# A change to a kernel

A Trainium2 kernel in raw Bass. Each change is traced through the code before it is run; then its result is given, and at the end why.

## The inputs

From the reference program:

~~~python
kernel_name = 'mk_flamingo_gated_d4_seqx_r4_1de105'
~~~

The reference program's inputs, by name, type and shape:

~~~text
x: float32 [16, 128, 256]
ctx_1024: float32 [16, 128, 256]
mask_Bx1xSxS2_ff1: float32 [16, 1, 128, 128]
g_xattn: float32 [4]
g_ffn: float32 [4]
L0_ffn_w_q: float32 [256, 512]
L0_ffn_w_k: float32 [256, 512]
L0_ffn_w_gate: float32 [256, 64]
L0_ffn_value_experts: float32 [8, 8, 256, 64]
L0_ffn_output_experts: float32 [8, 8, 64, 256]
L1_ffn_weight_q: int8 [256, 256]
L1_ffn_weight_scale: float32 [256]
L1_ffn_bias: float32 [256]
L2_xattn_Wq: float32 [256, 256]
L2_xattn_bq: float32 [256]
L2_xattn_Wk: float32 [256, 256]
L2_xattn_bk: float32 [256]
L2_xattn_Wv: float32 [256, 256]
L2_xattn_bv: float32 [256]
L2_xattn_Wp: float32 [256, 256]
L2_xattn_bp: float32 [256]
L2_xattn_r_w_bias: float32 [1, 1, 16, 16]
L2_xattn_r_r_bias: float32 [1, 1, 16, 16]
L2_xattn_Wo: float32 [256, 256]
L2_xattn_bo: float32 [256]
L2_ffn_U1: float32 [256, 64]
L2_ffn_V1: float32 [64, 1024]
L2_ffn_b1: float32 [1024]
L2_ffn_U2: float32 [1024, 64]
L2_ffn_V2: float32 [64, 256]
L2_ffn_b2: float32 [256]
L3_xattn_Wq: float32 [256, 256]
L3_xattn_bq: float32 [256]
L3_xattn_Wk: float32 [256, 256]
L3_xattn_bk: float32 [256]
L3_xattn_Wv: float32 [256, 256]
L3_xattn_bv: float32 [256]
L3_xattn_Wo: float32 [256, 256]
L3_xattn_bo: float32 [256]
L3_ffn_router: float32 [256, 8]
L3_ffn_experts_gate: float32 [8, 256, 128]
L3_ffn_experts_up: float32 [8, 256, 128]
L3_ffn_experts_down: float32 [8, 128, 256]
L3_ffn_shared_gate: float32 [256, 256]
L3_ffn_shared_up: float32 [256, 256]
L3_ffn_shared_down: float32 [256, 256]
~~~

## The kernel

This version passes the check below. Parts that the changes do not touch are left out, as marked.

~~~python
from contextlib import ExitStack
import math
import numpy as np
import concourse.bass as bass
from concourse import mybir
ALU = mybir.AluOpType
ACT = mybir.ActivationFunctionType
AX = mybir.AxisListType
F32 = mybir.dt.float32
F32R = mybir.dt.float32r
BF16 = mybir.dt.bfloat16
I32 = mybir.dt.int32
I8 = mybir.dt.int8
B = 16
S = 128
D = 256
DT = D // 128
H = 16
# ... lines 19 to 21 left out
def retention_tables():
# ... lines 23 to 26 left out
    scale = (base[None, :] ** (pos / f(512.0))[:, None]).astype(f)
# ... lines 28 to 47 left out
def after(n):
    return n + PRIME
def loads(n, parity, transfers=1):
    return after(n * (8 * transfers) + (16 - 8 * parity) * transfers)
def stores(n, parity):
    return after(n * 8 + (-8 * parity))
# ... lines 54 to 58 left out
def in_three_phases(engine, step):
    step(-1, 1, middle=False, tail=False)
    step(0, 0, tail=False)
    with engine.Fori(0, (B - 4) // 2) as i:
        step(i * 2 + 1, 1)
        step(i * 2 + 2, 0)
    step(B - 3, 1)
    step(B - 2, 0, ahead=False)
    step(B - 1, 1, ahead=False, front=False)
    step(B, 0, ahead=False, front=False, middle=False)
def in_four_phases(engine, step, chunk=lambda b, expert, kind: None):
    step(-1, 1, middle=False, tail=False, end=False)
    step(0, 0, tail=False, end=False)
    chunk(0, 0, 0)
    step(1, 1, end=False)
# ... lines 74 to 87 left out
    step(B, 0, ahead=False, front=False, middle=False)
    step(B + 1, 1, ahead=False, front=False, middle=False, tail=False)
def in_two_phases(engine, step):
    step(-1, 1, main=False)
    with engine.Fori(0, (B - 2) // 2) as i:
        step(i * 2, 0)
        step(i * 2 + 1, 1)
    step(B - 2, 0)
    step(B - 1, 1, front=False)
# ... lines 97 to 122 left out
class LayerNorm:
    def __init__(self, k, ctx, name):
        nc = k.nc
        self.k = k
        sb = lambda n, s: ctx.enter_context(nc.sbuf_tensor(f"{name}_{n}", s, F32))
        sem = lambda n: k.semaphore(ctx, f"{name}_{n}")
# ... lines 129 to 133 left out
    def statistics(self, dve, b, x):
        dve.bn_stats(self.stats[:, :], x).then_inc(self.stats_ready, 1)
        dve.wait_ge(self.stats_ready, after(b + 1))
        dve.memset(self.pace[:, :], 0.0)
        dve.bn_aggr(self.mv[:, :], self.stats[:, :]).then_inc(self.mv_ready, 1)
    def inverse_root(self, pool, b):
        pool.wait_ge(self.mv_ready, after(b + 1))
        pool.tensor_tensor(self.ve[:, :], self.mv[:, 1:2], self.k.eps[:, :], ALU.add).then_inc(self.ve_ready, 1)
        pool.wait_ge(self.ve_ready, after(b + 1))
        pool.tensor_tensor(self.rstd[:, :], self.ve[:, :], self.k.minus_half[:, :],
                           ALU.pow).then_inc(self.rstd_ready, 1)
    def normalize(self, dve, b, x):
        dve.wait_ge(self.rstd_ready, after(b + 1))
        return dve.tensor_scalar(self.xn[:, :], x, self.mv[:, 0:1], self.rstd[:, :],
                                 ALU.subtract, ALU.mult).then_inc(self.xn_ready, 1)
def stage_retention(k, x_in, x_out, next_weights):
    nc = k.nc
    with ExitStack() as ctx:
        sb = lambda n, s, t=F32: ctx.enter_context(nc.sbuf_tensor("ret_" + n, s, t))
        ps = lambda n, s, t=F32: ctx.enter_context(nc.psum_tensor("ret_" + n, s, t))
        sem = lambda n: k.semaphore(ctx, "ret_" + n)
# ... lines 155 to 161 left out
        ln = LayerNorm(k, ctx, "ret_ln")
# ... lines 163 to 165 left out
        qT = sb("qT", [128, DT, S])
# ... lines 167 to 171 left out
        xo = [sb(f"xo{u}", [128, D]) for u in range(2)]
# ... lines 173 to 199 left out
                def step(b, u, ahead=True, front=True, middle=True, tail=True, end=True):
                    nu = 1 - u
                    if ahead and (not isinstance(b, int) or b + 3 < B):
                        sp.wait_ge(xs_r, after(b + 2))
                        load_x(b + 3, nu)
                        sp.wait_ge(kT_r, after(b + 2))
                        load_transposed(b + 3, nu)
                    if end:
                        sp.wait_ge(xo_r, after(b - 1))
                        sp.dma_start(x_out[b - 2], xo[u][:, :]).then_inc(out_s[u], 16)
                        if not isinstance(b, int) or b < B:
                            load_residual(b, u)
                    if tail and (not isinstance(b, int) or b + 1 < B):
                        sp.wait_ge(pair_r, after(b))
                        load_context(b + 1, nu)
# ... lines 215 to 229 left out
                def step(b, u, ahead=True, front=True, middle=True, tail=True, end=True):
                    nu = 1 - u
                    if ahead:
                        ln.inverse_root(pool, b + 2)
                    if front:
                        pool.wait_ge(cT_loaded[nu], loads(b + 1, nu))
                        pool.wait_ge(kT_r, after(b + 1))
                        pool.tensor_tensor(k_parts[:, :, :, :], cT[nu][:, :, :, :],
                                           k_rot[:, :, :, :].to_broadcast([128, 2, DT, S]), ALU.mult).then_inc(kp_r, 1)
                        pool.wait_ge(kp_r, after(b + 2))
                        pool.wait_ge(scps_r, after(b * 4))
                        pool.tensor_tensor(kT[nu][:, :, :], k_parts[:, 0], k_parts[:, 1], ALU.add).then_inc(kT_r, 1)
# ... lines 242 to 294 left out
                def step(b, u, ahead=True, front=True, middle=True, tail=True, end=True):
                    if front:
                        act.wait_ge(qT_r, after(b + 2))
                        act.wait_ge(scps_r, after(b * 4 + 4))
                        for par in range(2):
                            last = act.activation(qz[:, :, par, :], qT[:, :, :], ACT.Copy, scale=k.pair_mask[:, par:par + 1])
                        last.then_inc(qz_r, 1)
                    if tail:
                        act.wait_ge(pair_r, after(b))
                        act.wait_ge(oT_r, after(b - 1))
                        act.activation(o_even[:, :, :], pair_out[:, :, 0, :], ACT.Copy, scale=k.pair_mask[:, 0:1]).then_inc(even_r, 1)
# ... lines 306 to 365 left out
class SwitchWeights:
    LOADED = 16 * 5
    def __init__(self, k, ctx):
        sb = lambda n, s, t=F32: ctx.enter_context(k.nc.sbuf_tensor("moa_" + n, s, t))
# ... lines 370 to 376 left out
    def load(self, engine):
        for tile, name in ((self.wg, "w_gate"), (self.wq, "w_q"), (self.wk, "w_k")):
            engine.dma_start(tile[:, :, :], self.ins["L0_ffn_" + name].rearrange("(t p) n -> p t n", p=128)).then_inc(self.loaded, 16)
        engine.dma_start(self.causal[:, :], self.ins["c_causal"]).then_inc(self.loaded, 16)
        engine.dma_start(self.rank[:, :, :], self.ins["c_rank"]).then_inc(self.loaded, 16)
# ... lines 382 to 390 left out
def stage_switch_attention(k, x_in, x_out, weights, chosen):
    nc = k.nc
    TOP = 17.33
    with ExitStack() as ctx:
        sb = lambda n, s, t=F32: ctx.enter_context(nc.sbuf_tensor("moa_" + n, s, t))
        ps = lambda n, s, t=F32: ctx.enter_context(nc.psum_tensor("moa_" + n, s, t))
        sem = lambda n: k.semaphore(ctx, "moa_" + n)
        x = [sb(f"x{u}", [128, D]) for u in range(2)]
        xo = [sb(f"xo{u}", [128, D]) for u in range(2)]
# ... lines 400 to 402 left out
        identb = sb("identb", [128, 128], BF16)
        ln = LayerNorm(k, ctx, "moa_ln")
# ... lines 405 to 407 left out
        qT, kT = sb("qT", [128, 4, S]), sb("kT", [128, 4, S])
# ... lines 409 to 424 left out
        t_ps = ps("t_ps", [128, 512])
# ... lines 426 to 431 left out
        x_stored = [sem(f"x_stored{u}") for u in range(2)]
# ... lines 433 to 442 left out
        oe_ready, out_done, xo_ready = map(sem, ("oe_ready", "out_done", "xo_ready"))
        with nc.Block() as block:
            @block.sync
            def _(sp):
                def load(b, u):
                    sp.dma_start(x[u][:, :], x_in[b]).then_inc(x_loaded[u], 16)
# ... lines 449 to 488 left out
            def _(dve):
                def statistics(n, v):
                    dve.wait_ge(x_loaded[v], loads(n, v))
                    ln.statistics(dve, n, x[v][:, :])
                def normalize(n, v):
                    dve.wait_ge(xT_ps, after(n))
                    ln.normalize(dve, n, x[v][:, :])
# ... lines 496 to 622 left out
            def _(pe):
# ... lines 624 to 700 left out
                in_two_phases(pe, step)
BIG = 1.0e30
def stage_distances(k, x_in, dist, later_weights):
    nc = k.nc
    TINY = 1.0e-30
    with ExitStack() as ctx:
        sb = lambda n, s, t=F32: ctx.enter_context(nc.sbuf_tensor("dist_" + n, s, t))
        ps = lambda n, s, t=F32: ctx.enter_context(nc.psum_tensor("dist_" + n, s, t))
        sem = lambda n: k.semaphore(ctx, "dist_" + n)
# ... lines 710 to 712 left out
        ln = LayerNorm(k, ctx, "dist_ln")
# ... lines 714 to 718 left out
        t_ps = ps("t_ps", [128, 512])
        ab_ps, bb_ps = ps("ab_ps", [128, 512]), ps("bb_ps", [128, 512])
        x_loaded, c_loaded, d_stored = ([sem(f"{n}{u}") for u in range(2)] for n in ("x_loaded", "c_loaded", "d_stored"))
        ones_set, xT_ps, yT_ready, aa_ready, products, square, root_ready, newton, d_ready = map(sem, (
            "ones_set", "xT_ps", "yT_ready", "aa_ready", "products", "square", "root_ready", "newton", "d_ready"))
        with nc.Block() as block:
            @block.sync
            def _(sp):
# ... lines 727 to 731 left out
                def step(b, u, ahead=True, front=True, middle=True, tail=True):
                    nu = 1 - u
                    if ahead and (not isinstance(b, int) or b + 3 < B):
                        sp.wait_ge(ln.xn_ready, after(b + 2))
                        load_x(b + 3, nu)
                        sp.wait_ge(products, after(b + 2))
                        load_context(b + 3, nu)
                    if tail:
                        sp.wait_ge(d_ready, after(b))
                        sp.dma_start(dist[b - 1], d[nu][:, :]).then_inc(d_stored[nu], 16)
# ... lines 742 to 744 left out
                in_three_phases(sp, step)
# ... lines 746 to 748 left out
            def _(pool):
                k.prime(pool)
                pool.memset(ones[:, :], 1.0).then_inc(ones_set, 1)
                with pool.Fori(0, B) as b:
                    ln.inverse_root(pool, b)
            @block.vector
            def _(dve):
                def statistics(n, v):
                    dve.wait_ge(x_loaded[v], loads(n, v))
                    ln.statistics(dve, n, x[v][:, :])
                def normalize(n, v):
                    dve.wait_ge(xT_ps, after(n))
                    ln.normalize(dve, n, x[v][:, :])
                def step(b, u, ahead=True, front=True, middle=True, tail=True):
                    nu = 1 - u
                    if ahead:
                        statistics(b + 2, u)
                    if middle:
                        dve.wait_ge(products, after(b + 1))
                        dve.wait_ge(aa_ready, after(b + 1))
                        dve.tensor_scalar(norms[:, :], bb_ps[:, 0:S], aa[:, u:u + 1], None, ALU.add).then_inc(square, 1)
# ... lines 770 to 772 left out
                    if middle:
                        dve.wait_ge(square, after(b * 3 + 1))
                        dve.scalar_tensor_tensor(raw[:, :], ab_ps[:, 0:S], -2.0, norms[:, :], ALU.mult, ALU.add).then_inc(square, 1)
                    if tail:
                        dve.wait_ge(newton, after(b * 3 - 2))
                        dve.reciprocal(safe[:, :], floor[:, :]).then_inc(newton, 1)
                    if ahead:
                        normalize(b + 2, u)
                    if tail:
                        dve.wait_ge(newton, after(b * 3 - 1))
                        dve.tensor_tensor(quot[:, :], d2[:, :], safe[:, :], ALU.mult).then_inc(newton, 1)
                        dve.wait_ge(newton, after(b * 3))
                        dve.wait_ge(d_stored[nu], stores(b - 1, nu))
                        dve.tensor_tensor(d[nu][:, :], quot[:, :], root[:, :], ALU.add).then_inc(d_ready, 1)
# ... lines 787 to 790 left out
                statistics(0, 0)
                normalize(0, 0)
                in_three_phases(dve, step)
            @block.scalar
            def _(act):
                later_weights.load(act)
                def step(b, u, ahead=True, front=True, middle=True, tail=True):
                    nu = 1 - u
                    if front:
                        act.wait_ge(c_loaded[nu], loads(b + 1, nu, 2))
                        act.wait_ge(square, after(b * 3))
                        act.wait_ge(aa_ready, after(b + 1))
                        act.activation(csq[:, :], c[nu][:, :], ACT.Square, accum_out=aa[:, nu:nu + 1]).then_inc(aa_ready, 1)
                        act.wait_ge(products, after(b + 1))
                        act.wait_ge(xT_ps, after(b + 2))
                        act.activation(yT[:, :, :], t_ps[:, 0:D].rearrange("p (t s) -> p t s", s=S), ACT.Copy)
                        act.activation(y2T[:, :, :], t_ps[:, 0:D].rearrange("p (t s) -> p t s", s=S), ACT.Square).then_inc(yT_ready, 1)
                    if middle:
                        act.wait_ge(square, after(b * 3 + 3))
                        act.wait_ge(d_ready, after(b))
                        act.activation(root[:, :], d2[:, :], ACT.Sqrt).then_inc(root_ready, 1)
                in_three_phases(act, step)
            @block.tensor
            def _(pe):
                def step(b, u, ahead=True, front=True, middle=True, tail=True):
                    nu = 1 - u
                    if front:
                        pe.wait_ge(ln.xn_ready, after(b + 2))
                        pe.wait_ge(yT_ready, after(b + 1))
                        for t in range(DT):
                            last = pe.transpose(t_ps[:, 128 * t:128 * t + 128], ln.xn[:, 128 * t:128 * t + 128], k.ident[:, :])
                        last.then_inc(xT_ps, 1)
                        pe.wait_ge(c_loaded[nu], loads(b + 1, nu, 2))
# ... lines 824 to 831 left out
                in_three_phases(pe, step)
def stage_warp(k, dist, costs, steps, path):
    nc = k.nc
    with ExitStack() as ctx:
        sb = lambda n, s, t=F32: ctx.enter_context(nc.sbuf_tensor("warp_" + n, s, t))
        ps = lambda n, s, t=F32: ctx.enter_context(nc.psum_tensor("warp_" + n, s, t))
        sem = lambda n: k.semaphore(ctx, "warp_" + n)
# ... lines 839 to 841 left out
        t_ps = ps("t_ps", [128, 512])
        dist_in, big_set, zero_set, row_min, row_ready, costs_out = map(sem, ("dist_in", "big_set", "zero_set", "row_min", "row_ready", "costs_out"))
        tables_in, bulk, steps_out, steps_in, entry_ready, entry_T, onehot_ready = map(sem, (
            "tables_in", "bulk", "steps_out", "steps_in", "entry_ready", "entry_T", "onehot_ready"))
        with ExitStack() as forward:
# ... lines 847 to 852 left out
            with nc.Block() as block:
# ... lines 854 to 870 left out
                def _(dve):
# ... lines 872 to 874 left out
                    dve.tensor_tensor_scan(rr[:, 0, 1:W], dd[:, 0, :], zeros[:, :], 0.0, ALU.add, ALU.add).then_inc(row_ready, 1)
                    def row(i, j):
# ... lines 877 to 880 left out
                        dve.tensor_tensor_scan(rr[:, i, 1:W], low[j][:, :],
                                               dd[:, i, :], BIG, ALU.min, ALU.add).then_inc(row_ready, 1)
                    for i in range(1, S):
                        row(i, i % 2)
        with ExitStack() as bulk_ctx:
# ... lines 886 to 894 left out
            with nc.Block() as block:
# ... lines 896 to 907 left out
                def _(dve):
# ... lines 909 to 919 left out
                    dve.tensor_tensor(diag[:, :, :], low[:, :, :], stay[:, :, :], ALU.mult).then_inc(bulk, 1)
                    dve.wait_ge(bulk, after(6))
                    dve.tensor_tensor_scan(nxt[:, :], go_left[:, 0:B * S], diag[:, :, :].rearrange("p b j -> p (b j)"), 0.0,
                                           ALU.mult, ALU.add).then_inc(bulk, 1)
# ... lines 924 to 926 left out
                    def lookup(n):
                        dve.wait_ge(entry_ready, after(n))
                        dve.scalar_tensor_tensor(hit[:, :], iota_row, entry[0:B, S - n:S - n + 1], chase[:, S - n, :],
                                                 ALU.is_equal, ALU.mult,
                                                 accum_out=entry[0:B, S - n - 1:S - n]).then_inc(entry_ready, 1)
                    for n in range(1, S):
                        lookup(n)
                    dve.wait_ge(entry_T, after(1))
                    dve.wait_ge(steps_out, after(16))
                    dve.tensor_tensor(low[:, :, :], iota_b, t_ps[:, 0:B].unsqueeze(2).to_broadcast([128, B, S]), ALU.is_equal).then_inc(bulk, 1)
                    dve.wait_ge(bulk, after(8))
                    dve.tensor_tensor_scan(nxt[:, ::-1], go_left[:, 1:B * S + 1][:, ::-1],
                                           low[:, :, :].rearrange("p b j -> p (b j)")[:, ::-1], 0.0, ALU.mult, ALU.add).then_inc(bulk, 1)
                @block.tensor
                def _(pe):
                    pe.wait_ge(entry_ready, after(S))
                    pe.transpose(t_ps[:, 0:128], entry[:, :], k.ident[:, :]).then_inc(entry_T, 1)
def stage_align_int8(k, x_in, path, x_out, later_weights):
    nc = k.nc
    ROUND = 1.5 * 2.0 ** 23
    QMAX, QMIN, QEPS = 127.0, -128.0, 1e-6
    with ExitStack() as ctx:
        sb = lambda n, s, t=F32: ctx.enter_context(nc.sbuf_tensor("int8_" + n, s, t))
        ps = lambda n, s, t=F32: ctx.enter_context(nc.psum_tensor("int8_" + n, s, t))
        sem = lambda n: k.semaphore(ctx, "int8_" + n)
        x = [sb(f"x{u}", [128, D]) for u in range(2)]
        c = [sb(f"c{u}", [128, D]) for u in range(2)]
        p = [sb(f"p{u}", [128, S]) for u in range(2)]
# ... lines 955 to 972 stand in the diff
                def load(n, v):
# ... lines 974 to 984 stand in the diff
                sp.dma_start(w8[:, :, :], k.ins["w_int8T"].rearrange("(t p) n -> p t n", p=128)).then_inc(weights_in, 16)
# ... lines 986 to 1070 stand in the diff
    n = D // 2
    inv = np.exp(np.arange(n, dtype=f) * f(-math.log(10000.0) / (n - 1))).astype(f)
    st = (pos[:, None] * inv[None, :]).astype(f)
    return np.ascontiguousarray(np.concatenate([np.sin(st), np.cos(st)], axis=-1).astype(f).T)
class AttentionWeights:
    def __init__(self, k, ctx, layer, relative):
        sb = lambda n, s: ctx.enter_context(k.nc.sbuf_tensor(f"{layer}_{n}", s, F32))
        self.ins, self.layer, self.relative = k.ins, layer, relative
        self.nc = k.nc
        self.loaded = k.nc.alloc_semaphore(f"{layer}_weights_loaded")
        self.LOADED = 16 * (13 if relative else 8)
        self.wq, self.wk, self.wv, self.wo = (sb(n, [128, DT, D]) for n in ("wq", "wk", "wv", "wo"))
        self.bq, self.bk = sb("bq", [128, DT]), sb("bk", [128, DT])
        self.bv, self.bo = sb("bv", [128, D]), sb("bo", [128, D])
        if relative:
            self.wp, self.sinT, self.bp = sb("wp", [128, DT, D]), sb("sinT", [128, DT, S]), sb("bp", [128, DT])
            self.rw, self.rr = sb("rw", [128, DT]), sb("rr", [128, DT])
    def load(self, engine):
        w = lambda n: self.ins[f"{self.layer}_xattn_{n}"]
        column = lambda a: a.rearrange("(t p) -> p t", p=128)
        row = lambda a: a.rearrange("(a n) -> a n", a=1).to_broadcast([128, D])
        for tile, name in ((self.wq, "Wq"), (self.wk, "Wk"), (self.wv, "Wv"), (self.wo, "Wo")):
            engine.dma_start(tile[:, :, :], w(name).rearrange("(t p) n -> p t n", p=128)).then_inc(self.loaded, 16)
        with self.nc.allow_non_contiguous_dma(reason="small bias columns"):
# ... lines 1095 to 1105 left out
def stage_attention(k, x_in, x_out, layer, gate, relative, weights, bounce=None):
# ... lines 1107 to 1113 left out
    with ExitStack() as ctx:
        sb = lambda n, s, t=F32: ctx.enter_context(nc.sbuf_tensor(f"{layer}_{n}", s, t))
        ps = lambda n, s, t=F32: ctx.enter_context(nc.psum_tensor(f"{layer}_{n}", s, t))
        sem = lambda n: k.semaphore(ctx, f"{layer}_{n}")
# ... lines 1118 to 1120 left out
        xo = [sb(f"xo{u}", [128, D]) for u in range(2)]
        wq, wk, wv, wo = weights.wq, weights.wk, weights.wv, weights.wo
        bq, bk, bv, bo = weights.bq, weights.bk, weights.bv, weights.bo
        ln = LayerNorm(k, ctx, f"{layer}_ln")
        xnT = sb("xnT", [128, DT, S])
        qT = sb("qT", [128, DT, S])
# ... lines 1127 to 1134 left out
        if relative:
# ... lines 1136 to 1140 left out
            shifted = sb("shifted", [128, H, S])
# ... lines 1142 to 1146 left out
        a_ps = ps("a_ps", [128, 512])
        b_ps = ps("b_ps", [128, 512])
        if relative:
            xT_at, oT_at, v_at, out_at = b_ps[:, 0:D], b_ps[:, D:2 * D], a_ps[:, 0:D], b_ps[:, 0:D]
        else:
            xT_at, oT_at, v_at, out_at = a_ps[:, 0:D], a_ps[:, 0:D], b_ps[:, 0:D], b_ps[:, 0:D]
        r_ps = [ps(f"r_ps{j}", [128, 4, S]) for j in range(2)]
        s_ps = [ps(f"s_ps{j}", [128, 4, S]) for j in range(4)]
# ... lines 1155 to 1160 left out
        x_loaded, res_loaded, cT_loaded, x_stored = map(parity, ("x_loaded", "res_loaded", "cT_loaded", "x_stored"))
        setup, pe_ps = sem("setup"), sem("pe_ps")
        xT_ps, xT_ready, qk_done, v_done, q_ready, k_ready, v_ready, res_ready = map(sem, (
            "xT_ps", "xT_ready", "qk_done", "v_done", "q_ready", "k_ready", "v_ready", "res_ready"))
        k_ready_act = sem("k_ready_act")
        s_done, max_ready, prob_ready, pT_ps, pT_ready, pT_ready_act = map(sem, (
            "s_done", "max_ready", "prob_ready", "pT_ps", "pT_ready", "pT_ready_act"))
        pv_done, rt_ready, norm_ready, oT_ps, oT_ready, out_done, xo_ready = map(sem, (
            "pv_done", "rt_ready", "norm_ready", "oT_ps", "oT_ready", "out_done", "xo_ready"))
        if relative:
# ... lines 1171 to 1173 left out
            rel_done, rel_out, mask_ready, att_ready, masked_ready, added = map(sem, (
                "rel_done", "rel_out", "mask_ready", "att_ready", "masked_ready", "added"))
        n_setup = 10 if relative else 4
        with nc.Block() as block:
            @block.sync
            def _(sp):
# ... lines 1180 to 1199 left out
                def read_group(b, u, r):
                    group = bounce[u][4 * r * PLANE:4 * (r + 1) * PLANE]
                    sp.wait_ge(rel_written[r], after(b * 16 + 48))
                    sp.dma_start(shifted[:, 4 * r:4 * r + 4, :],
                                 group.rearrange("(i n) -> i n", i=4)[:, S:S + S * S].rearrange(
                                     "i (s j) -> s i j", s=S)).then_inc(rel_read[r], 16)
                def step(b, u, ahead=True, front=True, middle=True, tail=True):
                    nu = 1 - u
                    more = not isinstance(b, int) or -2 < b < B - 3
                    b_less = not isinstance(b, int) or b + 2 < B
                    if tail:
                        sp.wait_ge(xo_ready, after(b))
                        sp.dma_start(x_out[b - 1], xo[nu][:, :]).then_inc(x_stored[nu], 16)
                        if not isinstance(b, int) or b + 1 < B:
# ... lines 1214 to 1232 left out
                in_three_phases(sp, step)
                for u in range(2):
                    sp.wait_ge(x_stored[u], after(16 * B // 2))
            @block.gpsimd
            def _(pool):
                def bias_residual(n, v_):
                    pool.wait_ge(res_loaded[v_], loads(n, v_))
                    pool.tensor_tensor(res[v_][:, :], res[v_][:, :], gbo[:, :], ALU.add).then_inc(res_ready, 1)
                def step(b, u, ahead=True, front=True, middle=True, tail=True):
                    def add_mask(g):
                        heads = slice(4 * g, 4 * g + 4)
                        pool.wait_ge(masked_ready, after(b * 4 + (g + 1)))
                        pool.tensor_tensor(att[:, heads, :], masked[:, heads, :], mask_add[:, :].unsqueeze(1).to_broadcast([128, 4, S]),
                                           ALU.add).then_inc(added, 1)
                    if ahead:
                        ln.inverse_root(pool, b + 2)
                    if middle and relative:
                        for g in range(4):
                            add_mask(g)
                        bias_residual(b, u)
                    if tail and not relative:
                        bias_residual(b - 1, 1 - u)
                k.prime(pool)
                pool.memset(v[:, :, :, :], 1.0).then_inc(setup, 1)
                if relative:
                    pool.memset(rel[:, :, :], 0.0).then_inc(setup, 1)
                step(-2, 0, front=False, middle=False, tail=False)
                pool.wait_ge(setup, after(n_setup))
                in_three_phases(pool, step)
            @block.vector
            def _(dve):
                def statistics(n, v_):
                    dve.wait_ge(x_loaded[v_], loads(n, v_))
                    ln.statistics(dve, n, x[v_][:, :])
                def normalize(n, v_):
                    dve.wait_ge(xT_ps, after(n))
                    ln.normalize(dve, n, x[v_][:, :])
                def keys(n):
                    dve.wait_ge(k_ready_act, after(n + 1))
                    dve.wait_ge(s_done, after(n * 4))
                    for t in range(DT):
                        last = dve.tensor_scalar(kz[:, t, 0, :], a_ps[:, D + t * S:D + t * S + S], bk[:, t:t + 1],
                                                 k.pair_mask[:, 0:1], ALU.add, ALU.mult)
                    last.then_inc(k_ready, 1)
                def values(n, v_):
                    dve.wait_ge(v_done, after(n + 1))
                    dve.wait_ge(pv_done, after(n - 1))
                    dve.tensor_tensor(heads_of(v[:, v_, :, :])[:, :, :, 0:HD], by_half(v_at), by_half(bv[:, :]),
                                      ALU.add).then_inc(v_ready, 1)
                def over_sums(n):
                    dve.wait_ge(pv_done, after(n + 1))
                    dve.reciprocal(rtotal[:, :].rearrange("p (f h) -> p f h", f=2), heads_out[:, :, :, HD]).then_inc(rt_ready, 1)
                    dve.wait_ge(rt_ready, after(n + 1))
                    dve.wait_ge(oT_ps, after(n))
                    dve.tensor_tensor(by_half(o_norm[:, :]), heads_out[:, :, :, 0:HD],
                                      rtotal[:, :].rearrange("p (f h) -> p f h", f=2).unsqueeze(3).to_broadcast([128, 2, HALF, HD]),
                                      ALU.mult).then_inc(norm_ready, 1)
                def result(n, v_):
                    dve.wait_ge(out_done, after(n + 1))
                    dve.wait_ge(res_ready, after(n + 1))
                    dve.wait_ge(x_stored[v_], stores(n, v_))
                    dve.scalar_tensor_tensor(xo[v_][:, :], out_at, k.gates[:, gate:gate + 1], res[v_][:, :],
                                             ALU.mult, ALU.add).then_inc(xo_ready, 1)
# ... lines 1296 to 1299 left out
                def step_relative(b, u, ahead=True, front=True, middle=True, tail=True):
                    nu = 1 - u
                    def add_relative(r):
# ... lines 1303 to 1305 left out
                        dve.tensor_tensor(att[:, 4 * r:4 * r + 4, :], s_ps[r][:, :, :],
                                          shifted[:, 4 * r:4 * r + 4, :], ALU.add).then_inc(att_ready, 1)
                    def times_mask(g):
# ... lines 1309 to 1311 left out
                        dve.tensor_tensor(masked[:, heads, :], att[:, heads, :], mask[u][:, :].unsqueeze(1).to_broadcast([128, 4, S]),
                                          ALU.mult).then_inc(masked_ready, 1)
# ... lines 1314 to 1317 left out
                    if ahead:
                        statistics(b + 2, u)
                    if tail:
                        maxima(b - 1, 3)
                    if middle:
                        dve.wait_ge(mask_loaded[u], loads(b, u))
# ... lines 1324 to 1406 left out
            def _(act):
# ... lines 1408 to 1430 left out
                def copy_odd_keys(n):
                    act.wait_ge(qk_done, after(n + 1))
                    act.wait_ge(s_done, after(n * 4))
                    for t in range(DT):
                        last = act.activation(kz[:, t, 1, :], a_ps[:, D + t * S:D + t * S + S], ACT.Identity,
                                              bias=k_bias[:, t:t + 1], scale=k.pair_mask[:, 1:2])
# ... lines 1437 to 1657 left out
class LowRankWeights:
    LOADED = 16 * 6
    def __init__(self, k, ctx):
        sb = lambda n, s: ctx.enter_context(k.nc.sbuf_tensor("lr_" + n, s, F32))
# ... lines 1662 to 1665 left out
    def load(self, engine):
        row = lambda a: a.rearrange("(a n) -> a n", a=1)
        engine.dma_start(self.u1[:, :, :], self.ins["L2_ffn_U1"].rearrange("(t p) n -> p t n", p=128)).then_inc(self.loaded, 16)
        engine.dma_start(self.u2[:, :, :], self.ins["L2_ffn_U2"].rearrange("(t p) n -> p t n", p=128)).then_inc(self.loaded, 16)
        engine.dma_start(self.v1[0:RANK, :], self.ins["L2_ffn_V1"]).then_inc(self.loaded, 16)
        engine.dma_start(self.v1[RANK:RANK + 1, :], row(self.ins["L2_ffn_b1"])).then_inc(self.loaded, 16)
        engine.dma_start(self.v2[0:RANK, :], self.ins["L2_ffn_V2"]).then_inc(self.loaded, 16)
        engine.dma_start(self.v2[RANK:RANK + 1, :], row(self.ins["L2_ffn_b2"])).then_inc(self.loaded, 16)
def stage_low_rank_ffn(k, x_in, x_out, weights):
    nc = k.nc
    FT = FF // 128
    with ExitStack() as ctx:
        sb = lambda n, s, t=F32: ctx.enter_context(nc.sbuf_tensor("lr_" + n, s, t))
        ps = lambda n, s, t=F32: ctx.enter_context(nc.psum_tensor("lr_" + n, s, t))
        sem = lambda n: k.semaphore(ctx, "lr_" + n)
        x = [sb(f"x{u}", [128, D]) for u in range(2)]
        xo = [sb(f"xo{u}", [128, D]) for u in range(2)]
        res = [sb(f"res{u}", [128, D]) for u in range(2)]
        u1, v1, u2, v2 = weights.u1, weights.v1, weights.u2, weights.v2
        ln = LayerNorm(k, ctx, "lr_ln")
# ... lines 1686 to 1688 left out
        t_ps, p_ps, q_ps, o_ps = (ps(n, [128, 512]) for n in ("t_ps", "p_ps", "q_ps", "o_ps"))
        h_ps = [ps(f"h_ps{j}", [128, 4, S]) for j in range(2)]
        x_loaded, res_loaded, x_stored = ([sem(f"{n}{u}") for u in range(2)] for n in ("x_loaded", "res_loaded", "x_stored"))
        ones_set, xT_ps, xT_ready, p_done, p_ready, h_done, h_ready, q_done, q_ready, out_done, xo_ready = map(sem, (
# ... lines 1693 to 1705 left out
                def step(b, u, ahead=True, front=True, middle=True, tail=True):
                    nu = 1 - u
                    more = not isinstance(b, int) or b + 3 < B
                    if ahead and more:
                        sp.wait_ge(ln.xn_ready, after(b + 2))
                        load_x(b + 3, nu)
                    if tail:
                        sp.wait_ge(xo_ready, after(b))
                        sp.dma_start(x_out[b - 1], xo[nu][:, :]).then_inc(x_stored[nu], 16)
                        if not isinstance(b, int) or b + 1 < B:
                            load_residual(b + 1, nu)
# ... lines 1717 to 1806 left out
class MixtureWeights:
    LOADED = 16 * 9
    def __init__(self, k, ctx):
        sb = lambda n, s: ctx.enter_context(k.nc.sbuf_tensor("mix_" + n, s, F32))
# ... lines 1811 to 1816 left out
    def load(self, engine):
        w = lambda n: self.ins["L3_ffn_" + n]
        engine.dma_start(self.router[:, :, :], w("router").rearrange("(t p) n -> p t n", p=128)).then_inc(self.loaded, 16)
        for t in range(DT):
            rows = slice(128 * t, 128 * t + 128)
            engine.dma_start(self.gate[:, t, :, :], w("experts_gate")[:, rows, :].rearrange("e p n -> p e n")).then_inc(self.loaded, 16)
            engine.dma_start(self.up[:, t, :, :], w("experts_up")[:, rows, :].rearrange("e p n -> p e n")).then_inc(self.loaded, 16)
        engine.dma_start(self.sgate[:, :, :], w("shared_gate").rearrange("(t p) n -> p t n", p=128)).then_inc(self.loaded, 16)
        engine.dma_start(self.sup[:, :, :], w("shared_up").rearrange("(t p) n -> p t n", p=128)).then_inc(self.loaded, 16)
        engine.dma_start(self.down[:, 0:E, :], w("experts_down").rearrange("e p n -> p e n")).then_inc(self.loaded, 16)
        engine.dma_start(self.down[:, E:NT, :], w("shared_down").rearrange("(t p) n -> p t n", p=128)).then_inc(self.loaded, 16)
def stage_mixture_ffn(k, x_in, x_out, weights):
    nc = k.nc
    with ExitStack() as ctx:
        sb = lambda n, s, t=F32: ctx.enter_context(nc.sbuf_tensor("mix_" + n, s, t))
        ps = lambda n, s, t=F32: ctx.enter_context(nc.psum_tensor("mix_" + n, s, t))
        sem = lambda n: k.semaphore(ctx, "mix_" + n)
        x = [sb(f"x{u}", [128, D]) for u in range(2)]
        xo = [sb(f"xo{u}", [128, D]) for u in range(2)]
# ... lines 1836 to 1838 left out
        ln = LayerNorm(k, ctx, "mix_ln")
# ... lines 1840 to 1851 left out
        t_ps, o_ps = ps("t_ps", [128, 512]), ps("o_ps", [128, 512])
# ... lines 1853 to 1856 left out
        in_loaded = [sem(f"in_loaded{u}") for u in range(2)]
        x_stored = [sem(f"x_stored{u}") for u in range(2)]
        consts, xT_ps, xT_ready, xT_lo_ready, logits, rstep, zs_ready, ez_ready, gu_done, act_ready, hid_ready = map(sem, (
            "consts", "xT_ps", "xT_ready", "xT_lo_ready", "logits", "rstep", "zs_ready", "ez_ready", "gu_done", "act_ready", "hid_ready"))
        hT_ps, hT_hi_ready, hT_lo_ready, out_done, xo_ready = map(sem, ("hT_ps", "hT_hi_ready", "hT_lo_ready", "out_done", "xo_ready"))
# ... lines 1862 to 1865 left out
        with nc.Block() as block:
            @block.sync
            def _(sp):
                def load(b, u):
                    sp.dma_start(x[u][:, :], x_in[b]).then_inc(in_loaded[u], 16)
# ... lines 1871 to 1903 left out
            def _(dve):
                def statistics(n, v):
                    dve.wait_ge(in_loaded[v], loads(n, v))
                    ln.statistics(dve, n, x[v][:, :])
                def normalize(n, v):
                    dve.wait_ge(xT_ps, after(n))
                    ln.normalize(dve, n, x[v][:, :])
# ... lines 1911 to 2056 left out
def build(nc, ins, out):
    k = Kernel(nc, ins, out)
    with ExitStack() as ctx:
        sb = lambda n, s, t=F32: ctx.enter_context(nc.sbuf_tensor(n, s, t))
        sem = lambda n: ctx.enter_context(nc.semaphore(n))
        k.ident = sb("ident", [128, 128])
# ... lines 2063 to 2065 left out
        k.gates = sb("gates", [128, 8])
# ... lines 2067 to 2133 left out
    arrays.update(c_q_rot=q_rot, c_k_rot=k_rot, c_decay=decay, c_ident=_np.eye(128, dtype=_np.float32),
                  c_pair_mask=pair_masks())
# ... lines 2136 to 2150 left out
~~~

## The check

Each version is built for the chip and then run in the instruction-level simulator with its race detector on. The run must end, and the outputs must be finite and agree with the reference within bounds. A version can fail by a data race, a semaphore race, a deadlock, NaN or inf, wrong values, a read of memory that it has not written, or a refusal by the build. The simulator fills memory that was never written with NaN and refuses most reads of bytes that still belong to an earlier tile.

## Change 1, to the kernel above

~~~diff
--- before.py
+++ after.py
@@ -955,18 +955,21 @@
         xo = [sb(f"xo{u}", [128, D]) for u in range(2)]
         w8, w = sb("w8", [128, DT, D // 4], I32), sb("w", [128, DT, D], BF16)
         w_scale, bias = sb("w_scale", [128, D]), sb("bias", [128, D])
-        identb = sb("identb", [128, 128], BF16)
+        scaled_weight, gated_bias = sb("scaled_weight", [128, D]), sb("gated_bias", [128, D])
+        minus_round = sb("minus_round", [128, 1])
         ln = LayerNorm(k, ctx, "int8_ln")
         xa = sb("xa", [128, 2, D])
-        amax, scale, inv = sb("amax", [128, 1]), sb("scale", [128, 1]), sb("inv", [128, 1])
-        shifted, q = sb("shifted", [128, D]), sb("q", [128, D], BF16)
+        xab = sb("xab", [128, 2, D])
+        amax, scale, inv = sb("amax", [128, 1]), sb("scale", [128, 2]), sb("inv", [128, 1])
+        shifted, clipped = sb("shifted", [128, D]), sb("clipped", [128, D])
         qT = sb("qT", [128, DT, S], BF16)
-        scaled, biased = sb("scaled", [128, D]), sb("biased", [128, D])
-        e_ps, t_ps, a_ps = ps("e_ps", [128, 512]), ps("t_ps", [128, 1024], BF16), ps("a_ps", [128, 512])
+        scaled = sb("scaled", [128, 2, D])
+        e_ps, t_ps, a_ps = ps("e_ps", [128, 512]), ps("t_ps", [128, 512]), ps("a_ps", [128, 512])
         in_loaded = [sem(f"in_loaded{u}") for u in range(2)]
         x_stored = [sem(f"x_stored{u}") for u in range(2)]
-        weights_in, weights_cast, expanded, xa_ready, step_done, qT_ps, qT_ready, acc_done, out_step, xo_ready = map(sem, (
-            "weights_in", "weights_cast", "expanded", "xa_ready", "step_done", "qT_ps", "qT_ready", "acc_done", "out_step", "xo_ready"))
+        weights_in, weights_cast, expanded, xa_ready, step_done, qT_ps, qT_ready, acc_done, scaled_ready, xo_ready = map(sem, (
+            "weights_in", "weights_cast", "expanded", "xa_ready", "step_done", "qT_ps", "qT_ready", "acc_done", "scaled_ready", "xo_ready"))
+        xab_ready, setup = sem("xab_ready"), sem("setup")
         with nc.Block() as block:
             @block.sync
             def _(sp):
@@ -974,11 +977,11 @@
                     sp.dma_start(x[v][:, :], x_in[n]).then_inc(in_loaded[v], 16)
                     sp.dma_start(c[v][:, :], k.ins["ctx_1024"][n]).then_inc(in_loaded[v], 16)
                     sp.dma_start(p[v][:, :], path[:, bass.ds(n, 1), :].rearrange("i a j -> i (a j)")).then_inc(in_loaded[v], 16)
-                def step(b, u, front=True, main=True):
-                    if main:
-                        if not isinstance(b, int) or b + 2 < B:
-                            sp.wait_ge(xa_ready, after(b + 1))
-                            load(b + 2, u)
+                def step(b, u, ahead=True, front=True, middle=True, tail=True):
+                    if ahead and (not isinstance(b, int) or -2 < b < B - 3):
+                        sp.wait_ge(xa_ready, after(b + 2))
+                        load(b + 3, 1 - u)
+                    if middle:
                         sp.wait_ge(xo_ready, after(b + 1))
                         sp.dma_start(x_out[b], xo[u][:, :]).then_inc(x_stored[u], 16)
                 load(0, 0)
@@ -986,85 +989,104 @@
                 sp.dma_start(w_scale[:, :], k.ins["L1_ffn_weight_scale"].rearrange("(a n) -> a n", a=1).to_broadcast([128, D])).then_inc(weights_in, 16)
                 sp.dma_start(bias[:, :], k.ins["L1_ffn_bias"].rearrange("(a n) -> a n", a=1).to_broadcast([128, D])).then_inc(weights_in, 16)
                 load(1, 1)
-                in_two_phases(sp, step)
+                in_three_phases(sp, step)
                 for u in range(2):
                     sp.wait_ge(x_stored[u], after(16 * B // 2))
             @block.gpsimd
             def _(pool):
                 k.prime(pool)
-                pool.tensor_copy(identb[:, :], k.ident[:, :]).then_inc(weights_cast, 1)
+                pool.memset(minus_round[:, :], -ROUND).then_inc(setup, 1)
                 pool.wait_ge(weights_in, after(48))
                 pool.tensor_copy(w[:, :, :], w8[:, :, :].bitcast(I8)).then_inc(weights_cast, 1)
-                with pool.Fori(0, B) as b:
-                    ln.inverse_root(pool, b)
+                def step(b, u, ahead=True, front=True, middle=True, tail=True):
+                    if ahead:
+                        ln.inverse_root(pool, b + 2)
+                    if middle:
+                        pool.wait_ge(xab_ready, after(b + 1))
+                        pool.wait_ge(scaled_ready, after(b + 1))
+                        pool.wait_ge(x_stored[u], stores(b, u))
+                        pool.tensor_tensor(xo[u][:, :], scaled[:, u, :], xab[:, u, :], ALU.add).then_inc(xo_ready, 1)
+                    if ahead:
+                        pool.wait_ge(xa_ready, after(b + 3))
+                        pool.wait_ge(xo_ready, after(b + 1))
+                        pool.tensor_tensor(xab[:, u, :], xa[:, u, :], gated_bias[:, :], ALU.add).then_inc(xab_ready, 1)
+                pool.wait_ge(setup, after(3))
+                step(-2, 0, front=False, middle=False, tail=False)
+                in_three_phases(pool, step)
             @block.scalar
             def _(act):
                 for w_later in later_weights:
                     w_later.load(act)
+                act.wait_ge(setup, after(3))
+                def step(b, u, ahead=True, front=True, middle=True, tail=True):
+                    if front:
+                        act.wait_ge(qT_ps, after(b + 2))
+                        act.wait_ge(acc_done, after(b + 1))
+                        act.activation(qT[:, :, :], t_ps[:, 0:D].rearrange("p (t s) -> p t s", s=S), ACT.Identity,
+                                       bias=minus_round[:, :]).then_inc(qT_ready, 1)
+                in_three_phases(act, step)
             @block.vector
             def _(dve):
-                def step(b, u, front=True, main=True):
+                def step(b, u, ahead=True, front=True, middle=True, tail=True):
                     nu = 1 - u
                     n = b + 1
                     if front:
-                        dve.wait_ge(in_loaded[nu], loads(n, nu, 3))
-                        dve.wait_ge(expanded, after(n + 1))
-                        dve.wait_ge(xo_ready, after(n - 1))
-                        dve.scalar_tensor_tensor(xa[:, nu, :], e_ps[:, 0:D], k.gates[:, 1:2], x[nu][:, :],
+                        ln.normalize(dve, n, xa[:, nu, :])
+                    if ahead:
+                        dve.wait_ge(in_loaded[u], loads(b + 2, u, 3))
+                        dve.wait_ge(expanded, after(b + 3))
+                        dve.wait_ge(xab_ready, after(b + 1))
+                        dve.scalar_tensor_tensor(xa[:, u, :], e_ps[:, 0:D], k.gates[:, 1:2], x[u][:, :],
                                                  ALU.mult, ALU.add).then_inc(xa_ready, 1)
-                        dve.wait_ge(xa_ready, after(n + 1))
-                        ln.statistics(dve, n, xa[:, nu, :])
-                    if main:
-                        dve.wait_ge(qT_ps, after(b + 1))
-                        dve.wait_ge(acc_done, after(b))
-                        dve.tensor_scalar(qT[:, :, :], t_ps[:, 0:D].rearrange("p (t s) -> p t s", s=S), QMIN, None, ALU.max).then_inc(qT_ready, 1)
-                        dve.wait_ge(acc_done, after(b + 1))
-                        dve.scalar_tensor_tensor(scaled[:, :], a_ps[:, 0:D], scale[:, :], w_scale[:, :], ALU.mult, ALU.mult).then_inc(out_step, 1)
-                        dve.wait_ge(out_step, after(b * 2 + 1))
-                        dve.tensor_tensor(biased[:, :], scaled[:, :], bias[:, :], ALU.add).then_inc(out_step, 1)
-                        dve.wait_ge(out_step, after(b * 2 + 2))
-                        dve.wait_ge(x_stored[u], stores(b, u))
-                        dve.scalar_tensor_tensor(xo[u][:, :], biased[:, :], k.gates[:, 5:6], xa[:, u, :], ALU.mult, ALU.add).then_inc(xo_ready, 1)
-                    if front:
-                        ln.normalize(dve, n, xa[:, nu, :])
+                    if front:
                         dve.wait_ge(ln.xn_ready, after(n + 1))
                         dve.tensor_reduce(amax[:, :], ln.xn[:, :], AX.X, ALU.max, apply_absolute_value=True).then_inc(step_done, 1)
+                    if ahead:
+                        dve.wait_ge(xa_ready, after(b + 3))
+                        ln.statistics(dve, b + 2, xa[:, u, :])
+                    if front:
                         dve.wait_ge(step_done, after(n * 5 + 1))
-                        dve.wait_ge(out_step, after(n * 2))
-                        dve.tensor_scalar(scale[:, :], amax[:, :], QEPS, 1.0 / QMAX, ALU.max, ALU.mult).then_inc(step_done, 1)
+                        dve.tensor_scalar(scale[:, nu:nu + 1], amax[:, :], QEPS, 1.0 / QMAX, ALU.max, ALU.mult).then_inc(step_done, 1)
+                    if middle:
+                        dve.wait_ge(acc_done, after(b + 1))
+                        dve.wait_ge(xo_ready, after(b - 1))
+                        dve.scalar_tensor_tensor(scaled[:, u, :], a_ps[:, 0:D], scale[:, u:u + 1], scaled_weight[:, :],
+                                                 ALU.mult, ALU.mult).then_inc(scaled_ready, 1)
+                    if front:
                         dve.wait_ge(step_done, after(n * 5 + 2))
-                        dve.reciprocal(inv[:, :], scale[:, :]).then_inc(step_done, 1)
+                        dve.reciprocal(inv[:, :], scale[:, nu:nu + 1]).then_inc(step_done, 1)
                         dve.wait_ge(step_done, after(n * 5 + 3))
                         dve.tensor_scalar(shifted[:, :], ln.xn[:, :], inv[:, :], ROUND, ALU.mult, ALU.add).then_inc(step_done, 1)
                         dve.wait_ge(step_done, after(n * 5 + 4))
                         dve.wait_ge(qT_ps, after(n))
-                        dve.tensor_scalar(q[:, :], shifted[:, :], -ROUND, QMAX, ALU.add, ALU.min).then_inc(step_done, 1)
-                        if not main:
-                            dve.wait_ge(weights_in, after(48))
-                in_two_phases(dve, step)
+                        dve.tensor_scalar(clipped[:, :], shifted[:, :], ROUND + QMIN, ROUND + QMAX, ALU.max, ALU.min).then_inc(step_done, 1)
+                dve.wait_ge(weights_in, after(48))
+                dve.tensor_scalar(scaled_weight[:, :], w_scale[:, :], k.gates[:, 5:6], None, ALU.mult).then_inc(setup, 1)
+                dve.tensor_scalar(gated_bias[:, :], bias[:, :], k.gates[:, 5:6], None, ALU.mult).then_inc(setup, 1)
+                step(-2, 0, front=False, middle=False, tail=False)
+                in_three_phases(dve, step)
             @block.tensor
             def _(pe):
-                def step(b, u, front=True, main=True):
+                def step(b, u, ahead=True, front=True, middle=True, tail=True):
                     nu = 1 - u
-                    if front:
-                        pe.wait_ge(in_loaded[nu], loads(b + 1, nu, 3))
-                        pe.wait_ge(xa_ready, after(b + 1))
-                        pe.matmul(e_ps[:, 0:D], p[nu][:, :], c[nu][:, :], start=True, stop=True).then_inc(expanded, 1)
-                        if not main:
-                            pe.wait_ge(weights_cast, after(2))
-                    if main:
-                        pe.wait_ge(step_done, after(b * 5 + 5))
-                        pe.wait_ge(qT_ready, after(b))
+                    if ahead:
+                        pe.wait_ge(in_loaded[u], loads(b + 2, u, 3))
+                        pe.wait_ge(xa_ready, after(b + 2))
+                        pe.matmul(e_ps[:, 0:D], p[u][:, :], c[u][:, :], start=True, stop=True).then_inc(expanded, 1)
+                    if front:
+                        pe.wait_ge(step_done, after(b * 5 + 10))
+                        pe.wait_ge(qT_ready, after(b + 1))
                         for t in range(DT):
-                            last = pe.transpose(t_ps[:, 128 * t:128 * t + 128], q[:, 128 * t:128 * t + 128], identb[:, :])
+                            last = pe.transpose(t_ps[:, 128 * t:128 * t + 128], clipped[:, 128 * t:128 * t + 128], k.ident[:, :])
                         last.then_inc(qT_ps, 1)
-                    if main:
-                        pe.wait_ge(qT_ready, after(b + 1))
-                        pe.wait_ge(out_step, after(b * 2))
+                        pe.wait_ge(qT_ready, after(b + 2))
+                        pe.wait_ge(scaled_ready, after(b + 1))
                         for t in range(DT):
                             last = pe.matmul(a_ps[:, 0:D], qT[:, t, :], w[:, t, :], start=(t == 0), stop=(t == DT - 1))
                         last.then_inc(acc_done, 1)
-                in_two_phases(pe, step)
+                step(-2, 0, front=False, middle=False, tail=False)
+                pe.wait_ge(weights_cast, after(1))
+                in_three_phases(pe, step)
 def sinusoid_reversed_T():
     f = np.float32
     pos = np.arange(S - 1, -1, -1, dtype=f)
~~~

### Trace

**Step 1, the hunks.**
- Allocations: `identb`, `q` and `biased` go. `scaled_weight`, `gated_bias`, `minus_round`, `xab` and `clipped` come. `scale` becomes two columns, `scaled` two slots, and `t_ps` fp32 [128,512]. `out_step` goes; `scaled_ready`, `xab_ready` and `setup` come.
- sync: three phases; `load(b + 3, 1 - u)` behind `xa_ready`, store in `middle`.
- gpsimd: memset of `minus_round`, int8 cast, final add into `xo`, add into `xab`.
- scalar: `t_ps` to `qT` with bias `minus_round`.
- vector: `xa` two batches ahead, setup products, clip before the transpose.
- tensor: expansion two ahead, fp32 transposes and product in `front`.

**Step 2, operands.** `t_ps` is 512 × 4 = 2048 bytes, one bank. `e_ps` and `a_ps` are one bank each. The transposes take fp32 `clipped` and fp32 `k.ident` and write fp32, which matches the PSUM page's rule that a transpose writes its input dtype. ScalarE reads PSUM and writes bf16 to SBUF, which is legal. The Pool operands (`scaled`, `xab`, `xa`, `gated_bias`, `xo`) are all SBUF. Each DVE instruction has at most one PSUM tensor input. SBUF growth is about 7 KiB added against 2.75 KiB removed; the total cannot be formed from the printed lines.

**Step 3, arithmetic.** ROUND is 12582912. `shifted` is rounded as before, then clipped to 12582784..12583039, integers exact in fp32. Adding -ROUND gives -128..127, exact in bf16. The old result was (acc·scale·w_scale + bias)·g + xa. The new one is acc·scale·(w_scale·g) + (xa + bias·g), the same up to rounding. The values agree.

**Step 4, setup.** `weights_in` reaches 48 from w8, `w_scale` and `bias`. DVE waits for 48 and then adds two to `setup`; Pool's memset adds one. Pool and ACT wait only for `after(3)`, the full sum, so neither increment can stand in for another. Does DVE read `scaled_weight` safely without a `setup` wait? Pool passes `setup` 3 before `inverse_root(0)`, and DVE's first normalize waits on `rstd_ready`, so the write is complete. `w` is covered by `weights_cast` 1, its only remaining increment.

**Step 5, loads.** b=-1: `xa_ready` 1, load(2,0). b=0: `xa_ready` 2, load(3,1). The Fori ends at b=12, load(15,1). b=13 fails `b < B - 3`. All sixteen are loaded once. `loads(0,0,3)` = 48, `loads(1,1,3)` = 24+24 = 48, `loads(3,1,3)` = 72+24 = 96, matching three transfers of 16. `xa_ready` for batch b+1 follows `expanded`, so `x`, `c` and `p` of that slot are read before the overwrite.

**Step 6, PE.** Step -2: expansion 0, with `xa_ready` 0. Step -1: waits `xa_ready` 1, expansion 1; `step_done` 5; transpose; `qT_ready` 1; `scaled_ready` 0; acc 0. Step 0: `xa_ready` 2; `step_done` 10; `qT_ready` 1 before `t_ps` is rewritten; then `qT_ready` 2 and `scaled_ready` 1 before `a_ps` is rewritten. Step 14 does batch 15 with `step_done` 80. ACT waits `acc_done` b+1 before writing `qT`, so the matmul of batch b has read it. No bank has two engines on it at once.

**Step 7, DVE buffers.** Can `xa[:, u]` be overwritten too early? `xab_ready` after(b+1) says Pool read batch b, and DVE's own `normalize(b)` was waited through `xn_ready` in the step before. Next `mv`: `bn_aggr(b+2)` follows the wait `xn_ready` after(n+1) when front is on, which covers the normalize read. Pool's read of `mv` was finished before `rstd_ready`. In step -1, normalize(0) likewise precedes statistics(1). `rstd` is rewritten only after `mv_ready` b+3, hence after normalize(b+1). `stats` is free because the previous `bn_aggr` led to `rstd_ready`. `clipped` waits `qT_ps` after(n). The five `step_done` increments match waits 5n+1 to 5n+4.

**Step 8, `scale` without the old `out_step` wait.** Column nu is written in step b while `scaled(b-1)` read it. With ahead, `expanded` after(b+3) comes from PE step b, and PE step b-1 waited `scaled_ready` after(b), so this is ordered. At b=14 there is no ahead. Column 1 was last read by `scaled(13)`, and DVE waits `step_done` 76, posted by `amax`, a later DVE instruction. The PSUM page says VectorE's queue is strict FIFO, and the increment fires on completion; a read-before-write there has a later completed instruction between. This closes, though it rests on one engine finishing in order. The read of `scale[:, u]` is behind `step_done` 5b+2 from the previous step.

**Step 9, `scaled`, `xab`, `xo`.** `scaled[:, u]` for b waits `xo_ready` after(b-1), which is the add of b-2. Pool's add waits `xab_ready` b+1 and `scaled_ready` b+1. `xab[:, u]` for b+2 waits `xa_ready` b+3 and `xo_ready` b+1, so batch b's value was read. `xo[u]`: `stores(2,0)` = 16 and `stores(3,1)` = 24-8 = 16, each the earlier store of that slot. The last `xab` is batch 15, in step 13. The final sync waits of 128 match eight stores per parity.

**Step 10, a cycle?** DVE step b needs `rstd` b+1 (first act of Pool step b-1), `expanded` b+3, `xab_ready` b+1 (end of Pool step b-2) and `acc_done` b+1 (PE step b-1). Pool step b-2 needs `scaled` b-2 from DVE step b-2 and `xa` b from the same step. Pool's start of step b-1 needs `mv` b+1 from DVE step b-1. PE step b-1 needs `clipped` b and `scaled` b-1, both in DVE step b-1. PE's expansion in step b needs `xa` b+1 from DVE step b-1. Every edge points back to an earlier DVE step. In DVE step 0, middle needs `acc_done` 1, from PE step -1, which needs `step_done` 5 from DVE step -1. At b=14 and 15 only acc 14, acc 15, `xo_ready` 13 and 14 are needed. Sync's load b+2 is issued in its step b-1 before that step's store wait. No cycle appears.

**Step 11, negative waits.** The lowest is `after(-1)`, on `xab_ready` and `xo_ready`. The old DVE step had `after(n - 1)` with n=0, the same value, so PRIME covers it. New names go through `sem`, as the old ones did; the body of `k.prime` is left out.

**Step 12, weighing.** No fault was found. The riskiest new access is the rewrite of `scale[:, nu:nu + 1]` at b=14 against `scaled(13)`, closed by `dve.wait_ge(step_done, after(n * 5 + 1))` behind DVE's in-order queue. What remains is the unseen SBUF total. The forecast is that the version passes.

Verdict before the run: it passes the check (chance of passing: 88 in 100).

### Result

The version passed the check. It also gave the right result on a Trainium2 chip.

## Why change 1 passed

A near version failed with a data race:

~~~text
RaceCondition: Single-core race (core 0)
READ(int8_xab) without proper synchronization with prior op WRITE(int8_xab) which is Pool instruction #238, but this READ is only synchronized with Pool instructions through #237.
Prior Instruction I-4813 :  PL TensorTensor wait:S[int8_xo_ready]>=30 out=[dt.float32@int8_xab_set+256:[[512, 128], [1, 256]]] in=[dt.float32@int8_xa_set+256:[[512, 128], [1, 256]], dt.float32@int8_gated_bias_set:[[256, 128], [1, 256]]] op=AluOpType.add  update:S[int8_xab_ready]++1
[cut]
~~~

From that version to this one:

~~~diff
--- before.py
+++ after.py
@@ -1003,4 +1003,5 @@
                         ln.inverse_root(pool, b + 2)
                     if middle:
+                        pool.wait_ge(xab_ready, after(b + 1))
                         pool.wait_ge(scaled_ready, after(b + 1))
                         pool.wait_ge(x_stored[u], stores(b, u))
~~~

The easiest place to break is the final Pool add, which reads `xab[:, u, :]` that Pool itself wrote. It is kept right by `pool.wait_ge(xab_ready, after(b + 1))`, the one line the near version lacks.

The message gives the deciding rule: the checker wants a read ordered after the completion of the earlier Pool write. Program order on Pool did not satisfy it. The message names the writer: the add into `int8_xab_set+256`, slot 1, with `wait:S[int8_xo_ready]>=30`. It does not print the reader, which is likely the last `xo` add, batch 15.

The code shows why the race would appear only there. In step b up to 13, DVE waits `xab_ready` after(b+1) before `scaled` b, so `scaled_ready` carries the order to Pool. Steps 14 and 15 have no `ahead`. Batch 14 is still covered, because Pool's step 13 waits on `xo_ready` of batch 13, a later Pool instruction than the batch 14 write. For batch 15, DVE's `xo_ready` after(14) reaches only the batch 13 add. That add is likely #237, and the `xab` write directly behind it is #238. With the extra wait, `xab_ready` after(16) is met only by that last write. The near version on a chip: not run.

The trace in hindsight. The forecast was right. Step 9 closed the real risk in passing: "Pool's add waits `xab_ready` b+1 and `scaled_ready` b+1". It did not say that the first wait orders Pool against itself. Step 12 ranked the `scale` rewrite as riskiest instead.

One step is false. Step 10: "At b=14 and 15 only acc 14, acc 15, `xo_ready` 13 and 14 are needed". Step 14 still has `front`, so DVE also needs `rstd_ready` after(16) and `qT_ps` after(15). Both come from earlier steps, so there is still no cycle.

Step 2's space and step 11's PRIME rest on left-out lines; the pass settles both for this build. The pass also settles step 8 in the simulator.

To carry over. When a Pool add reads what an earlier Pool add wrote, look for a wait on the writer's own semaphore, and test the last trips, where a phase that carried the order through another engine is switched off.
